# A change to a kernel

A Trainium2 kernel in raw Bass. Each change is traced through the code before it is run; then its result is given, and at the end why.

## The inputs

The reference program's inputs, by name, type and shape:

~~~text
dense_ctx: float32 [2048, 16]
ids: int32 [2048, 27]
tbl_0: float32 [1250, 128]
tbl_1: float32 [1250, 128]
tbl_2: float32 [125000, 128]
tbl_3: float32 [1250, 128]
tbl_4: float32 [1000, 128]
tbl_5: float32 [1000, 128]
tbl_6: float32 [12500, 128]
tbl_7: float32 [1250, 128]
tbl_8: float32 [1000, 128]
tbl_9: float32 [12500, 128]
tbl_10: float32 [1000, 128]
tbl_11: float32 [1000, 128]
tbl_12: float32 [12500, 128]
tbl_13: float32 [1250, 128]
tbl_14: float32 [1250, 128]
tbl_15: float32 [1250, 128]
tbl_16: float32 [12500, 128]
tbl_17: float32 [1000, 128]
tbl_18: float32 [12500, 128]
tbl_19: float32 [12500, 128]
tbl_20: float32 [1000, 128]
tbl_21: float32 [12500, 128]
tbl_22: float32 [1250, 128]
tbl_23: float32 [1000, 128]
tbl_24: float32 [1000, 128]
tbl_25: float32 [1000, 128]
tbl_26: float32 [12500, 128]
W_top1: float32 [367, 512]
b_top1: float32 [512]
W_top2: float32 [512, 256]
b_top2: float32 [256]
W_top3: float32 [256, 1]
~~~

## The kernel

This version passes the check below.

~~~python
import concourse.bass as bass
from concourse import mybir
from contextlib import ExitStack
import numpy as np
P = 128
FEATURES = 27
DIM = 128
DENSE = 16
HALVES = 2
MACRO = HALVES * P
N_ONE_HOT = 9
def feature_order(table_rows):
    smallest = sorted(range(len(table_rows)), key=lambda f: (table_rows[f], f))[:N_ONE_HOT]
    one_hot = sorted(smallest)
    return [f for f in range(len(table_rows)) if f not in one_hot], one_hot
def pair_rows(order):
    rows = []
    for j in range(1, len(order)):
        for i in range(j):
            lo, hi = min(order[i], order[j]), max(order[i], order[j])
            rows.append(hi * (hi - 1) // 2 + lo)
    return rows
def build(nc, dense, ids, ids_t, tables, w1, b1, w2, b2, w3, out):
    f32, f32r, i32 = mybir.dt.float32, mybir.dt.float32r, mybir.dt.int32
    ALU, ACT = mybir.AluOpType, mybir.ActivationFunctionType
    batch = ids.shape[0]
    MACROS = batch // MACRO
    gathered, one_hot = feature_order([t.shape[0] for t in tables])
    NG, NO = len(gathered), len(one_hot)
    CHUNKS = 8
    ROWS_P = tables[one_hot[0]].shape[0] // CHUNKS
    HID1, HID2 = w2.shape
    NI = FEATURES - 1
    BLOCK = 32
    NJ = FEATURES - 1
    QUADS = P // 4
    BANK = 512
    BANKS = 2
    QB = QUADS // BANKS
    PAIRS = FEATURES * NJ // 2
    K1 = PAIRS + DENSE + 1
    KC = -(-K1 // P)
    K_LAST = K1 - (KC - 1) * P
    N1, N2 = HID1 // P, HID2 // P
    XP, OHR = 4, 8
    TB = -(-NG // 4)
    UPM = 2 * TB + NO
    GROUPS = ([(0, 1)] if NO % 2 else []) + [(k, 2) for k in range(NO % 2, NO, 2)]
    STEPS = [(k, n, c) for k, n in GROUPS for c in range(CHUNKS)]
    OPM = len(STEPS)
    AHEAD = GROUPS[1][0]
    MIDDLE = 2 * OHR
    HEAD = OHR
    EARLY = GROUPS[len(GROUPS) // 2][0]
    EARLY = GROUPS[len(GROUPS) // 2][0]
    ACT_PACKS = 18
    STAGES = 4
    EARLY_ROWS = 4 * (TB - 1)
    ID_PARTS = [(0, GROUPS[0][1]), (GROUPS[1][0], GROUPS[2][0]), (GROUPS[2][0], NO)]
    assert N2 == 2 and OPM % OHR == 0 and QB * NJ <= BANK and QUADS == BLOCK
    ctx = ExitStack()
    with ctx:
        def sb(name, shape, dt=f32):
            return ctx.enter_context(nc.sbuf_tensor(name, shape, dt))
        def sem(name):
            return ctx.enter_context(nc.semaphore(name))
        ident = sb("ident", [P, P])
        first_row = sb("first_row", [P, 1])
        table_hi = [sb(f"table_hi{k}", [P, CHUNKS, DIM], f32r) for k in range(NO)]
        table_lo = [sb(f"table_lo{k}", [P, CHUNKS, DIM], f32r) for k in range(NO)]
        index = [sb(f"index{h}", [P, FEATURES], i32) for h in range(HALVES)]
        rows = [sb(f"rows{h}", [P, NG * DIM]) for h in range(HALVES)]
        id_rows = sb("id_rows", [P, NO, MACRO], i32)
        id_steps = sb("id_steps", [P, NO, MACRO])
        hot = [sb(f"hot{s}", [P, 2, MACRO], f32r) for s in range(OHR)]
        waiting = sb("waiting", [P, NO, P])
        emb = [sb(f"emb{h}", [P, QUADS, 4, FEATURES]) for h in range(HALVES)]
        byj = sb("byj", [P, HALVES, NJ, BLOCK])
        free = [emb[1][:, :, :, :].rearrange("p q s f -> p (q s f)")[:, i * CHUNKS * DIM:(i + 1) * CHUNKS * DIM]
                for i in range(STAGES - 1)]
        free += [byj[:, :, :, :].rearrange("p h j i -> p (h j i)")[:, 0:CHUNKS * DIM]]
        stage = [f.rearrange("p (c d) -> p c d", c=CHUNKS) for f in free]
        feats = sb("feats", [P, HALVES, K1])
        feats_t = sb("feats_t", [P, KC, MACRO])
        w1_sb = sb("w1_sb", [P, KC, HID1])
        w2_sb = sb("w2_sb", [P, N1, HID2])
        b2_sb = sb("b2_sb", [P, N2])
        w3_sb = sb("w3_sb", [P, N2])
        h1 = sb("h1", [P, N1, MACRO])
        h2 = sb("h2", [P, N2, MACRO])
        ones = sb("ones", [P, 1])
        weighed_h2 = sb("weighed_h2", [P, MACRO])
        y_row = sb("y_row", [1, MACRO])
        look = [ctx.enter_context(nc.psum_tensor(f"look{i}", [P, BANK], f32)) for i in range(XP)]
        prod = ctx.enter_context(nc.psum_tensor("prod", [P, BANKS, BANK], f32))
        mlp = [ctx.enter_context(nc.psum_tensor(f"mlp{i}", [P, BANK], f32)) for i in range(2)]
        half_banks = [[mlp[1], mlp[0]], [look[0], look[1]]]
        zeroed = sem("zeroed")
        consts_made = sem("consts_made")
        pads_set = sem("pads_set")
        weights_in = sem("weights_in")
        stage_in = [sem(f"stage_in{s}") for s in range(STAGES)]
        hi_made = sem("hi_made")
        lo_made = sem("lo_made")
        index_in = [sem(f"index_in{h}") for h in range(HALVES)]
        gather_open = sem("gather_open")
        rows_in = [sem(f"rows_in{h}") for h in range(HALVES)]
        last_rows_in = [sem(f"last_rows_in{h}") for h in range(HALVES)]
        first_ids_in = [sem(f"first_ids_in{i}") for i in range(len(ID_PARTS) - 1)]
        ids_in = sem("ids_in")
        steps_made = sem("steps_made")
        hot_made = sem("hot_made")
        hot_used = sem("hot_used")
        turned_rows = sem("turned_rows")
        look_read = sem("look_read")
        joined = sem("joined")
        prod_full = sem("prod_full")
        blocks_turned = sem("blocks_turned")
        pairs_packed = sem("pairs_packed")
        last_packed = sem("last_packed")
        dense_in = sem("dense_in")
        turned_full = sem("turned_full")
        turned_read = sem("turned_read")
        l1_full, l1_read = sem("l1_full"), sem("l1_read")
        l2_full, l2_read = sem("l2_full"), sem("l2_read")
        h2_half_weighed = sem("h2_half_weighed")
        h2_weighed = sem("h2_weighed")
        l3_full, l3_read = sem("l3_full"), sem("l3_read")
        y_out = sem("y_out")
        N_WEIGHTS = KC + 4
        block = ctx.enter_context(nc.Block())
        def is_first(m):
            return isinstance(m, int) and m == 0
        def uses(m):
            return NO + m * UPM
        def rows_at(m, h):
            return 0 if h == 0 else TB if is_last(m) else TB + EARLY
        def table_at(k):
            return TB + k if k < EARLY else 2 * TB + k
        def use_before(m, v):
            if v >= XP:
                return uses(m) + (v - XP + 1)
            if is_first(m):
                return max(k for k in range(NO) if k % XP == v % XP) + 1
            return uses(m - 1) + (max(x for x in range(UPM) if x % XP == v % XP) + 1)
        def is_last(m):
            return isinstance(m, int) and m == MACROS - 1
        def over_macros(engine, body, last_body=None):
            body(0)
            body(1)
            with engine.Fori(2, MACROS - 1) as m:
                body(m)
            (last_body or body)(MACROS - 1)
        @block.sync
        def _(sp):
            def load_index(m, h):
                if not is_first(m):
                    sp.wait_ge(turned_rows, (m - 1) * (2 * TB) + (h + 1) * TB)
                sp.dma_start(index[h][:, :], ids[bass.ds(m * MACRO + h * P, P), :]).then_inc(index_in[h], 16)
            def load_first_ids(i):
                first, last = ID_PARTS[i]
                sp.dma_start(id_rows[0:ROWS_P, first:last, :],
                             ids_t[0:1, first:last, :].broadcast_to([ROWS_P, last - first, MACRO])).then_inc(
                                 first_ids_in[i] if i < len(ID_PARTS) - 1 else ids_in, 16)
            def load_ids(m):
                sp.wait_ge(steps_made, m + (len(ID_PARTS) - 1))
                sp.dma_start(id_rows[0:ROWS_P, :, :],
                             ids_t[bass.ds(m, 1), :, :].broadcast_to([ROWS_P, NO, MACRO])).then_inc(ids_in, 16)
            def load_stage(k):
                if k >= STAGES:
                    sp.wait_ge(lo_made, k - STAGES + 1)
                sp.dma_start(stage[k % STAGES][0:ROWS_P, :, :],
                             tables[one_hot[k]].rearrange("(p c) d -> p c d", c=CHUNKS)
                             ).then_inc(stage_in[k % STAGES], 16)
            def load_weights():
                for c in range(KC):
                    n = P if c < KC - 1 else K_LAST - 1
                    sp.dma_start(w1_sb[0:n, c, :], w1[c * P:c * P + n, :]).then_inc(weights_in, 16)
                sp.dma_start(w1_sb[K_LAST - 1:K_LAST, KC - 1, :], b1).then_inc(weights_in, 16)
                sp.dma_start(w2_sb[:, :, :], w2.rearrange("(c p) n -> p c n", p=P)).then_inc(weights_in, 16)
                sp.dma_start(b2_sb[:, :], b2).then_inc(weights_in, 16)
                sp.dma_start(w3_sb[:, :], w3).then_inc(weights_in, 16)
            def store_y(u, halves=0):
                sp.wait_ge(l3_read, u + halves)
                sp.dma_start(out[bass.ds((u - 1) * MACRO, MACRO), :].rearrange("b o -> o b"),
                             y_row[0:1, :]).then_inc(y_out, 16)
            def macro(m, ids=True):
                if ids:
                    load_ids(m + 2)
                load_index(m + 1, 0)
                if not isinstance(m, int) or m >= 2:
                    store_y(m - 1)
                load_index(m + 1, 1)
            load_index(0, 0)
            load_stage(0)
            load_first_ids(0)
            load_stage(1)
            load_stage(2)
            load_first_ids(1)
            load_index(0, 1)
            load_stage(3)
            load_first_ids(2)
            for k in range(4, NO):
                load_stage(k)
            load_ids(1)
            load_weights()
            macro(0)
            macro(1)
            with sp.Fori(2, MACROS - 2) as m:
                macro(m)
            macro(MACROS - 2, ids=False)
            store_y(MACROS - 2)
            store_y(MACROS - 1)
            store_y(MACROS, halves=1)
            sp.wait_ge(y_out, 16 * MACROS)
        @block.gpsimd
        def _(pool):
            nc.gpsimd.memset(ident[:, :], 0.0).then_inc(zeroed, 1)
            nc.gpsimd.iota(first_row[:, :], pattern=[[0, 1]], base=0, channel_multiplier=CHUNKS,
                           allow_small_or_imprecise_dtypes=True).then_inc(consts_made, 1)
            pool.wait_ge(zeroed, 1)
            nc.gpsimd.affine_select(out=ident[:, :], in_=ident[:, :], compare_op=ALU.not_equal, fill=1.0,
                                    base=0, pattern=[[-1, P]], channel_multiplier=1).then_inc(consts_made, 1)
            def gather_macro(m):
                for h in range(HALVES):
                    pool.wait_ge(index_in[h], m * 16 + 16)
                    if not is_first(m):
                        pool.wait_ge(turned_rows, (m - 1) * (2 * TB) + (h + 1) * TB)
                    pool.sem_inc(gather_open, 1)
                    for g, f in enumerate(gathered):
                        nc.gpsimd.indirect_dma_start(
                            out=rows[h][:, g * DIM:(g + 1) * DIM], out_offset=None, in_=tables[f],
                            in_offset=bass.IndirectOffsetOnAxis(ap=index[h][:, f:f + 1], axis=0),
                        ).then_inc(rows_in[h] if g < EARLY_ROWS else last_rows_in[h], 16)
            over_macros(pool, gather_macro)
        @block.tensor
        def _(pe):
            pe.wait_ge(consts_made, 2)
            pe.wait_ge(pads_set, 3)
            def open_look(m, v):
                pe.wait_ge(look_read, use_before(m, v))
                return look[v % XP]
            def turn_rows(m, h):
                pe.wait_ge(rows_in[h], (m + 1) * (16 * EARLY_ROWS))
                for t in range(TB):
                    if t == TB - 1:
                        pe.wait_ge(last_rows_in[h], (m + 1) * (16 * (NG - EARLY_ROWS)))
                    bank = open_look(m, rows_at(m, h) + t)
                    for g in range(min(4, NG - 4 * t)):
                        at = (4 * t + g) * DIM
                        last = nc.tensor.transpose(bank[:, g * P:(g + 1) * P], rows[h][:, at:at + DIM], ident[:, :])
                    last.then_inc(turned_rows, 1)
            def look_up(m, open_bank, first_table, last_table):
                for x, (k, n, c) in enumerate(STEPS):
                    if not first_table <= k < last_table:
                        continue
                    if c == 0:
                        bank = [open_bank(k + i) for i in range(n)]
                        if is_first(m):
                            pe.wait_ge(lo_made, k + n)
                    pe.wait_ge(hot_made, m * OPM + (x + 1))
                    for i in range(n):
                        seen = hot[x % OHR][0:ROWS_P, i, :]
                        nc.tensor.matmul(bank[i][:, 0:MACRO], table_hi[k + i][0:ROWS_P, c, :], seen,
                                         start=(c == 0), stop=False)
                        last = nc.tensor.matmul(bank[i][:, 0:MACRO], table_lo[k + i][0:ROWS_P, c, :], seen,
                                                start=False, stop=(c == CHUNKS - 1))
                    last.then_inc(hot_used, 1)
            def first_bank_of(k):
                if k >= XP:
                    pe.wait_ge(look_read, k - XP + 1)
                return look[k % XP]
            def products(m, h, first_quad=0, last_quad=QUADS):
                if not (is_first(m) and h == 0) and first_quad == 0:
                    pe.wait_ge(blocks_turned, m * 2 + h)
                for q in range(first_quad, last_quad):
                    bank = prod[:, q // QB, 0:NJ * QB].rearrange("p (j q) -> p j q", q=QB)
                    for s in range(4):
                        last = nc.tensor.matmul(bank[BLOCK * s:BLOCK * s + NI, :, q % QB],
                                                emb[h][:, q, s, 0:NI], emb[h][:, q, s, 1:FEATURES],
                                                start=True, stop=True, tile_position=(0, BLOCK * s))
                if last_quad == QUADS:
                    last.then_inc(prod_full, 1)
            def turn_chunk(c, h, bank, at):
                n = min(P, K1 - c * P)
                return nc.tensor.transpose(bank[0:n, at:at + P], feats[:, h, c * P:c * P + n], ident[:, :])
            def unit1(bank, at, n, lo, hi):
                for c in range(KC):
                    k = P if c < KC - 1 else K_LAST
                    done = nc.tensor.matmul(bank[:, at:at + hi - lo], w1_sb[0:k, c, n * P:(n + 1) * P],
                                            feats_t[0:k, c, lo:hi], start=(c == 0), stop=(c == KC - 1))
                return done
            def unit2(bank, at, n, lo, hi):
                for c in range(N1):
                    done = nc.tensor.matmul(bank[:, at:at + hi - lo], w2_sb[:, c, n * P:(n + 1) * P],
                                            h1[:, c, lo:hi], start=(c == 0), stop=(c == N1 - 1))
                return done
            def turn_feats(u, first=False):
                pe.wait_ge(pairs_packed, u)
                pe.wait_ge(dense_in, u * 16)
                for c in range(KC):
                    if c == 2 and not first:
                        pe.wait_ge(l3_read, u - 1)
                    for h in range(HALVES):
                        last = turn_chunk(c, h, mlp[c // 2], (c % 2) * MACRO + h * P)
                    if c % 2 == 1 or c == KC - 1:
                        last.then_inc(turned_full, 1)
            def layer1(u):
                pe.wait_ge(turned_read, u * 2)
                for n in range(N1):
                    last = unit1(mlp[n // 2], (n % 2) * MACRO, n, 0, MACRO)
                    if n % 2 == 1:
                        last.then_inc(l1_full, 1)
            def layer2(u):
                pe.wait_ge(l1_read, u * 2)
                for n in range(N2):
                    last = unit2(mlp[0], n * MACRO, n, 0, MACRO)
                last.then_inc(l2_full, 1)
            def layer3(u):
                pe.wait_ge(h2_weighed, u)
                nc.tensor.matmul(mlp[1][0:1, 0:MACRO], ones[:, :], weighed_h2[:, :],
                                 start=True, stop=True).then_inc(l3_full, 1)
            def turn_half(h):
                pe.wait_ge(pairs_packed, MACROS + h)
                if h == 1:
                    pe.wait_ge(last_packed, 1)
                pe.wait_ge(dense_in, MACROS * 16)
                for c in range(KC):
                    last = turn_chunk(c, h, half_banks[h][0], c * P)
                last.then_inc(turned_full, 1)
            def layer1_half(h):
                pe.wait_ge(turned_read, (MACROS - 1) * 2 + (h + 1))
                for n in range(N1):
                    last = unit1(half_banks[h][1], n * P, n, h * P, (h + 1) * P)
                last.then_inc(l1_full, 1)
            def layer2_half(h):
                pe.wait_ge(l1_read, (MACROS - 1) * 2 + (h + 1))
                for n in range(N2):
                    last = unit2(half_banks[h][0], n * P, n, h * P, (h + 1) * P)
                last.then_inc(l2_full, 1)
            def layer3_half(h):
                pe.wait_ge(l2_read, MACROS + h)
                for c in range(N2):
                    last = nc.tensor.matmul(half_banks[h][1][0:1, 0:P], w3_sb[:, c:c + 1], h2[:, c, h * P:(h + 1) * P],
                                            start=(c == 0), stop=(c == N2 - 1))
                last.then_inc(l3_full, 1)
            def open_tile1(m):
                pe.wait_ge(look_read, uses(m) + (rows_at(m, 1) + TB))
                pe.wait_ge(joined, m + 1)
            def macro(m):
                first = is_first(m)
                turn_rows(m, 0)
                if not isinstance(m, int) or m >= 2:
                    layer3(m - 1)
                look_up(m + 1, lambda k: open_look(m, table_at(k)), 0, AHEAD)
                pe.wait_ge(look_read, uses(m) + TB)
                products(m, 0)
                if not first:
                    turn_feats(m, isinstance(m, int) and m == 1)
                look_up(m + 1, lambda k: open_look(m, table_at(k)), AHEAD, EARLY)
                if not first:
                    if isinstance(m, int):
                        pe.wait_ge(weights_in, 16 * N_WEIGHTS)
                    layer1(m)
                turn_rows(m, 1)
                if not first:
                    layer2(m)
                look_up(m + 1, lambda k: open_look(m, table_at(k)), EARLY, NO)
                open_tile1(m)
                products(m, 1)
            def last_macro(m):
                turn_rows(m, 0)
                layer3(m - 1)
                pe.wait_ge(look_read, uses(m) + TB)
                products(m, 0, 0, QUADS // 2)
                turn_feats(m)
                products(m, 0, QUADS // 2, QUADS)
                layer1(m)
                turn_rows(m, 1)
                layer2(m)
                turn_half(0)
                open_tile1(m)
                products(m, 1)
                pe.wait_ge(turned_read, (MACROS - 1) * 2 + 1)
                layer3(m)
                layer1_half(0)
                turn_half(1)
                layer1_half(1)
                pe.wait_ge(l3_read, m)
                layer2_half(0)
                layer2_half(1)
                layer3_half(0)
                layer3_half(1)
            look_up(0, first_bank_of, 0, NO)
            over_macros(pe, macro, last_macro)
        def pack(copy, halves, j):
            at = j * (j - 1) // 2
            return copy(feats[:, halves[0]:halves[1], at:at + j], byj[:, halves[0]:halves[1], j - 1, 0:j])
        @block.scalar
        def _(act):
            def load_dense(m):
                if not is_first(m):
                    act.wait_ge(turned_full, m * 2)
                act.dma_start(feats[:, :, PAIRS:PAIRS + DENSE],
                              dense[bass.ds(m * MACRO, MACRO), :].rearrange("(h p) e -> p h e", p=P)
                              ).then_inc(dense_in, 16)
            def round_tables(k, n):
                for t in range(k, k + n):
                    act.wait_ge(stage_in[t % STAGES], 16 * (t // STAGES + 1))
                    nc.scalar.copy(table_hi[t][0:ROWS_P, :, :], stage[t % STAGES][0:ROWS_P, :, :]).then_inc(hi_made, 1)
            def copy_turned(m, h):
                for t in range(TB):
                    n = min(4, NG - 4 * t)
                    act.wait_ge(turned_rows, m * (2 * TB) + (h * TB + t + 1))
                    nc.scalar.copy(emb[h][:, :, :, 4 * t:4 * t + n].rearrange("p q s f -> p f s q"),
                                   look[(rows_at(m, h) + t) % XP][:, 0:n * P].rearrange("p (f s q) -> p f s q", s=4, q=QUADS)
                                   ).then_inc(look_read, 1)
            def copy_looked_up(m, bank_of, first_table, last_table):
                if first_table == 0 and not is_first(m):
                    act.wait_ge(joined, m)
                    act.wait_ge(prod_full, m * 2 - 1)
                for g, (k, n) in enumerate(GROUPS):
                    if not first_table <= k < last_table:
                        continue
                    if is_first(m) and g + 2 < len(GROUPS):
                        round_tables(*GROUPS[g + 2])
                    act.wait_ge(hot_used, m * OPM + (g + 1) * CHUNKS)
                    for i in range(k, k + n):
                        bank = look[bank_of(i) % XP]
                        nc.scalar.copy(emb[0][:, :, :, NG + i].rearrange("p q s -> p s q"),
                                       bank[:, 0:P].rearrange("p (s q) -> p s q", s=4))
                        nc.scalar.copy(waiting[:, i, :], bank[:, P:MACRO]).then_inc(look_read, 1)
            def relu1(u):
                for i in range(2):
                    act.wait_ge(l1_full, u * 2 + (i - 1))
                    nc.scalar.activation(h1[:, 2 * i:2 * i + 2, :].rearrange("p n b -> p (n b)"),
                                         mlp[i][:, :], ACT.Relu).then_inc(l1_read, 1)
            def relu2(u):
                if not (isinstance(u, int) and u == 1):
                    act.wait_ge(h2_weighed, u - 1)
                act.wait_ge(l2_full, u)
                for n in range(N2):
                    done = nc.scalar.activation(h2[:, n, :], mlp[0][:, n * MACRO:(n + 1) * MACRO], ACT.Relu,
                                                bias=b2_sb[:, n:n + 1])
                done.then_inc(l2_read, 1)
            def relu1_half(h):
                act.wait_ge(l1_full, (MACROS - 1) * 2 + (h + 1))
                nc.scalar.activation(h1[:, :, h * P:(h + 1) * P],
                                     half_banks[h][1][:, 0:N1 * P].rearrange("p (n b) -> p n b", n=N1),
                                     ACT.Relu).then_inc(l1_read, 1)
            def relu2_half(h):
                act.wait_ge(h2_weighed, MACROS - 1)
                act.wait_ge(l2_full, MACROS + h)
                for n in range(N2):
                    done = nc.scalar.activation(h2[:, n, h * P:(h + 1) * P], half_banks[h][0][:, n * P:(n + 1) * P],
                                                ACT.Relu, bias=b2_sb[:, n:n + 1])
                done.then_inc(l2_read, 1)
            def macro(m):
                first = is_first(m)
                copy_turned(m, 0)
                if not first:
                    load_dense(m)
                copy_looked_up(m + 1, table_at, 0, EARLY)
                if not first:
                    relu1(m)
                copy_turned(m, 1)
                if not first:
                    if isinstance(m, int):
                        act.wait_ge(weights_in, 16 * N_WEIGHTS)
                    relu2(m)
                copy_looked_up(m + 1, table_at, EARLY, NO)
            def last_macro(m):
                copy_turned(m, 0)
                load_dense(m)
                relu1(m)
                copy_turned(m, 1)
                relu2(m)
                act.wait_ge(blocks_turned, MACROS * 2)
                for j in range(ACT_PACKS, NJ + 1):
                    done = pack(nc.scalar.copy, (1, 2), j)
                done.then_inc(last_packed, 1)
                relu1_half(0)
                relu1_half(1)
                relu2_half(0)
                relu2_half(1)
            load_dense(0)
            for group in GROUPS[:2]:
                round_tables(*group)
            copy_looked_up(0, lambda k: k, 0, NO)
            over_macros(act, macro, last_macro)
        @block.vector
        def _(dve):
            nc.vector.memset(prod[:, :, :], 0.0).then_inc(pads_set, 1)
            nc.vector.memset(feats[:, :, K1 - 1:K1], 1.0).then_inc(pads_set, 1)
            nc.vector.memset(ones[:, :], 1.0).then_inc(pads_set, 1)
            dve.wait_ge(consts_made, 2)
            def compare_from(tables, made):
                first, last = tables
                nc.vector.tensor_scalar(id_steps[0:ROWS_P, first:last, :], id_rows[0:ROWS_P, first:last, :],
                                        first_row[0:ROWS_P, 0:1], None, ALU.subtract).then_inc(steps_made, 1)
                dve.wait_ge(steps_made, made)
            def make_first_steps(i):
                if i < len(ID_PARTS) - 1:
                    dve.wait_ge(first_ids_in[i], 16)
                else:
                    dve.wait_ge(ids_in, 16)
                compare_from(ID_PARTS[i], i + 1)
            def make_steps(m):
                dve.wait_ge(ids_in, m * 16 + 16)
                dve.wait_ge(hot_made, m * OPM)
                compare_from((0, NO), m + len(ID_PARTS))
            def make_rest(k, n):
                for t in range(k, k + n):
                    dve.wait_ge(hi_made, t + 1)
                    nc.vector.tensor_tensor(table_lo[t][0:ROWS_P, :, :], stage[t % STAGES][0:ROWS_P, :, :],
                                            table_hi[t][0:ROWS_P, :, :].bitcast(f32),
                                            ALU.subtract).then_inc(lo_made, 1)
            def make_hot(m, first_step, last_step):
                for x in range(first_step, last_step):
                    k, n, c = STEPS[x]
                    if is_first(m) and c == 0:
                        make_rest(k, n)
                        for i, (first, _) in enumerate(ID_PARTS):
                            if k == first:
                                make_first_steps(i)
                    if not (is_first(m) and x < OHR):
                        dve.wait_ge(hot_used, m * OPM + (x - OHR + 1))
                    nc.vector.tensor_scalar(hot[x % OHR][0:ROWS_P, 0:n, :], id_steps[0:ROWS_P, k:k + n, :],
                                            float(c), None, ALU.is_equal).then_inc(hot_made, 1)
            def copy_feats_t(u):
                dve.wait_ge(turned_full, u * 2 - 1)
                nc.vector.tensor_copy(feats_t[:, 0:2, :].rearrange("p c b -> p (c b)"), mlp[0][:, :]).then_inc(turned_read, 1)
                dve.wait_ge(turned_full, u * 2)
                nc.vector.tensor_copy(feats_t[0:K_LAST, 2, :], mlp[1][0:K_LAST, 0:MACRO]).then_inc(turned_read, 1)
            def copy_half(h):
                dve.wait_ge(turned_full, (MACROS - 1) * 2 + (h + 1))
                bank = half_banks[h][0]
                nc.vector.tensor_copy(feats_t[:, 0:2, h * P:(h + 1) * P],
                                      bank[:, 0:2 * P].rearrange("p (c b) -> p c b", c=2))
                nc.vector.tensor_copy(feats_t[0:K_LAST, 2, h * P:(h + 1) * P],
                                      bank[0:K_LAST, 2 * P:3 * P]).then_inc(turned_read, 1)
            def turn_blocks(m, h):
                dve.wait_ge(prod_full, m * 2 + (h + 1))
                if h == 0 and not is_first(m):
                    dve.wait_ge(pairs_packed, m)
                nc.vector.transpose(byj[:, h, :, :],
                                    prod[:, :, 0:NJ * QB].rearrange("p b (j q) -> p j b q", q=QB)
                                    ).then_inc(blocks_turned, 1)
            def pack_pairs(tiles, halves, end):
                dve.wait_ge(blocks_turned, tiles)
                for j in range(1, end):
                    done = pack(nc.vector.tensor_copy, halves, j)
                done.then_inc(pairs_packed, 1)
            def join_waiting(m):
                dve.wait_ge(look_read, uses(m))
                if not is_first(m):
                    dve.wait_ge(prod_full, m * 2)
                nc.vector.tensor_copy(emb[1][:, :, :, NG:FEATURES].rearrange("p q s f -> p f s q"),
                                      waiting[:, :, :].rearrange("p f (s q) -> p f s q", s=4)).then_inc(joined, 1)
            def weigh_h2(u):
                dve.wait_ge(l2_read, u)
                nc.vector.tensor_scalar(weighed_h2[:, :], h2[:, 0, :], w3_sb[:, 0:1], None, ALU.mult
                                        ).then_inc(h2_half_weighed, 1)
                dve.wait_ge(h2_half_weighed, u)
                nc.vector.scalar_tensor_tensor(weighed_h2[:, :], h2[:, 1, :], w3_sb[:, 1:2], weighed_h2[:, :],
                                               ALU.mult, ALU.add).then_inc(h2_weighed, 1)
            def copy_y(u, first=False):
                if not first:
                    dve.wait_ge(y_out, u * 16 - 16)
                dve.wait_ge(l3_full, u)
                nc.vector.tensor_copy(y_row[0:1, :], mlp[1][0:1, 0:MACRO]).then_inc(l3_read, 1)
            def copy_half_y(h):
                dve.wait_ge(l3_full, MACROS + h)
                if h == 0:
                    dve.wait_ge(y_out, (MACROS - 1) * 16)
                nc.vector.tensor_copy(y_row[0:1, h * P:(h + 1) * P], half_banks[h][1][0:1, 0:P]).then_inc(l3_read, 1)
            def tile_starts(m):
                if not is_first(m):
                    turn_blocks(m - 1, 1)
                    pack_pairs(m * 2, (0, 2), NJ + 1)
                if not isinstance(m, int) or m >= 2:
                    copy_y(m - 1, isinstance(m, int) and m == 2)
                join_waiting(m)
                if not is_last(m):
                    make_hot(m + 1, HEAD, MIDDLE)
                if not is_first(m):
                    copy_feats_t(m)
            def macro(m, steps=True):
                tile_starts(m)
                turn_blocks(m, 0)
                make_hot(m + 1, MIDDLE, OPM)
                if not is_first(m):
                    weigh_h2(m)
                if steps:
                    make_steps(m + 2)
                    make_hot(m + 2, 0, HEAD)
            make_hot(0, 0, OPM)
            make_steps(1)
            make_hot(1, 0, HEAD)
            for m in range(3):
                macro(m)
            with dve.Fori(3, MACROS - 2) as m:
                macro(m)
            macro(MACROS - 2, steps=False)
            tile_starts(MACROS - 1)
            turn_blocks(MACROS - 1, 0)
            pack_pairs(MACROS * 2 - 1, (0, 1), NJ + 1)
            copy_half(0)
            weigh_h2(MACROS - 1)
            turn_blocks(MACROS - 1, 1)
            pack_pairs(MACROS * 2, (1, 2), ACT_PACKS)
            copy_y(MACROS - 1)
            copy_half(1)
            copy_half_y(0)
            copy_half_y(1)
def kernel(**inputs):
    import concourse.bacc as bacc
    from concourse.bass_utils import run_bass_kernel_spmd
    nc = bacc.Bacc("TRN2", target_bir_lowering=False, num_devices=1)
    arrays = {}
    def give(name, array):
        array = np.ascontiguousarray(array)
        arrays[f"in_{name}"] = array
        return nc.dram_tensor(f"in_{name}", array.shape, mybir.dt.from_np(array.dtype), kind="ExternalInput").ap()
    tables = [np.asarray(inputs[f"tbl_{f}"]) for f in range(FEATURES)]
    gathered, one_hot = feature_order([t.shape[0] for t in tables])
    w1 = np.asarray(inputs["W_top1"])
    pairs = FEATURES * (FEATURES - 1) // 2
    rows = pair_rows(gathered + one_hot) + list(range(pairs, w1.shape[0]))
    ids = np.asarray(inputs["ids"])
    out = nc.dram_tensor("out_0", (ids.shape[0], 1), mybir.dt.float32, kind="ExternalOutput").ap()
    build(nc, give("dense", inputs["dense_ctx"]), give("ids", ids), give("ids_t", ids[:, one_hot].reshape(-1, MACRO, len(one_hot)).transpose(0, 2, 1)),
          [give(f"tbl_{f}", t) for f, t in enumerate(tables)],
          give("w1", w1[rows]), give("b1", np.asarray(inputs["b_top1"]).reshape(1, -1)),
          give("w2", inputs["W_top2"]), give("b2", np.asarray(inputs["b_top2"]).reshape(-1, P).T),
          give("w3", np.asarray(inputs["W_top3"]).reshape(-1, P).T), out)
    return run_bass_kernel_spmd(nc, [arrays], core_ids=[0]).results[0]["out_0"]
~~~

## The check

Each version is built for the chip and then run in the instruction-level simulator with its race detector on. The run must end, and the outputs must be finite and agree with the reference within bounds. A version can fail by a data race, a semaphore race, a deadlock, NaN or inf, wrong values, a read of memory that it has not written, or a refusal by the build. The simulator fills memory that was never written with NaN and refuses most reads of bytes that still belong to an earlier tile. The race detector takes semaphore waits and drains, with what follows from them, as order. Queue order serves between TensorE's matmuls and transposes, except in the row-tile case below; on another engine it does not order a compute instruction's write after an earlier compute instruction's read, whatever the distance. It also counts as data races, when nothing orders them, two engines on one PSUM bank and 32-partition quadrant, reads included; two matmuls from different row tiles of one tiling mode into one bank and quadrant; and two Pool instructions in which different Q7 cores both read or both write the same 16 partitions, the cores being counted from each operand's start partition. A wait on an engine's compute instruction covers its earlier compute instructions. Most reads of SBUF or PSUM bytes last written under another tensor's name are refused, padding included.

## Change 1, to the kernel above

~~~diff
--- before.py
+++ after.py
@@ -94,7 +94,7 @@
         look = [ctx.enter_context(nc.psum_tensor(f"look{i}", [P, BANK], f32)) for i in range(XP)]
         prod = ctx.enter_context(nc.psum_tensor("prod", [P, BANKS, BANK], f32))
         mlp = [ctx.enter_context(nc.psum_tensor(f"mlp{i}", [P, BANK], f32)) for i in range(2)]
-        half_banks = [[mlp[1], mlp[0]], [look[0], look[1]]]
+        half_banks = [[mlp[1], mlp[0], look[2]], [look[0], look[1], look[3]]]
         zeroed = sem("zeroed")
         consts_made = sem("consts_made")
         pads_set = sem("pads_set")
@@ -336,7 +336,7 @@
             def layer2_half(h):
                 pe.wait_ge(l1_read, (MACROS - 1) * 2 + (h + 1))
                 for n in range(N2):
-                    last = unit2(half_banks[h][0], n * P, n, h * P, (h + 1) * P)
+                    last = unit2(half_banks[h][2], n * P, n, h * P, (h + 1) * P)
                 last.then_inc(l2_full, 1)
             def layer3_half(h):
                 pe.wait_ge(l2_read, MACROS + h)
@@ -376,20 +376,19 @@
                 turn_feats(m)
                 products(m, 0, QUADS // 2, QUADS)
                 layer1(m)
+                layer2(m)
                 turn_rows(m, 1)
-                layer2(m)
                 turn_half(0)
                 open_tile1(m)
                 products(m, 1)
-                pe.wait_ge(turned_read, (MACROS - 1) * 2 + 1)
+                pe.wait_ge(l2_read, m)
+                layer1_half(0)
                 layer3(m)
-                layer1_half(0)
                 turn_half(1)
+                layer2_half(0)
                 layer1_half(1)
-                pe.wait_ge(l3_read, m)
-                layer2_half(0)
+                layer3_half(0)
                 layer2_half(1)
-                layer3_half(0)
                 layer3_half(1)
             look_up(0, first_bank_of, 0, NO)
             over_macros(pe, macro, last_macro)
@@ -452,7 +451,7 @@
                 act.wait_ge(h2_weighed, MACROS - 1)
                 act.wait_ge(l2_full, MACROS + h)
                 for n in range(N2):
-                    done = nc.scalar.activation(h2[:, n, h * P:(h + 1) * P], half_banks[h][0][:, n * P:(n + 1) * P],
+                    done = nc.scalar.activation(h2[:, n, h * P:(h + 1) * P], half_banks[h][2][:, n * P:(n + 1) * P],
                                                 ACT.Relu, bias=b2_sb[:, n:n + 1])
                 done.then_inc(l2_read, 1)
             def macro(m):
@@ -479,10 +478,9 @@
                 for j in range(ACT_PACKS, NJ + 1):
                     done = pack(nc.scalar.copy, (1, 2), j)
                 done.then_inc(last_packed, 1)
-                relu1_half(0)
-                relu1_half(1)
-                relu2_half(0)
-                relu2_half(1)
+                for h in range(HALVES):
+                    relu1_half(h)
+                    relu2_half(h)
             load_dense(0)
             for group in GROUPS[:2]:
                 round_tables(*group)
@@ -609,8 +607,8 @@
             weigh_h2(MACROS - 1)
             turn_blocks(MACROS - 1, 1)
             pack_pairs(MACROS * 2, (1, 2), ACT_PACKS)
+            copy_half(1)
             copy_y(MACROS - 1)
-            copy_half(1)
             copy_half_y(0)
             copy_half_y(1)
 def kernel(**inputs):
~~~

### Trace

1. The hunks, with M = MACROS and m = M-1.
 - `half_banks` gains a third bank per half: look[2] and look[3].
 - `layer2_half` writes that third bank instead of mlp[1] / look[0].
 - In PE `last_macro`, `layer2(m)` moves before `turn_rows(m, 1)`. The wait `turned_read >= 2m+1` becomes `l2_read >= m`. `layer1_half(0)` moves before `layer3(m)`. The wait `l3_read >= m` goes. The tail order becomes turn_half(1), layer2_half(0), layer1_half(1), layer3_half(0), layer2_half(1), layer3_half(1).
 - `relu2_half` reads the third bank.
 - On ACT the order becomes relu1_half(0), relu2_half(0), relu1_half(1), relu2_half(1).
 - On DVE `copy_half(1)` precedes `copy_y(M-1)`.

2. Sizes. NO=9 and NG=18, so TB=5, UPM=19 and uses(m)=9+19m. The mlp indices and `relu1` imply N1=4, and N2=2 is asserted. `layer2_half` fills 256 fp32 columns of a 512-column bank. `layer1_half` fills 512 columns, exactly one bank. Both fit. The new operands are PE writing PSUM and ACT reading PSUM, which the Trainium skill's page "PSUM — Partial Sum Buffer" allows.

3. Are look[2] and look[3] free when `layer2_half` writes them? In the last macro, turn_rows(m,0) uses numbers 0..4, banks 0,1,2,3,0. turn_rows(m,1) uses rows_at=TB, numbers 5..9, banks 1,2,3,0,1. ACT's copy_turned reads each and increments look_read, ending at uses(m)+10. `open_tile1` waits `look_read >= uses(m) + (rows_at(m, 1) + TB)`, which is uses(m)+10. It precedes products(m,1) and every half-layer write. No look_up follows, so the banks are idle. The same wait covers look[0] for turn_half(1) and look[1] for layer1_half(1).

4. Early `layer2(m)`. It waits `l1_read >= 2m`, raised by both activations of relu1(m), then writes mlp[0]. Its reader, relu1 with i=0, is finished by then, and h1 is complete. On ACT, relu1(m) stands before copy_turned(m,1), so this wait needs nothing from the displaced turn_rows(m,1). ACT then runs copy_turned(m,1), fed by the PE's turn_rows(m,1), and then relu2(m) with `l2_full >= m`, already raised. No cycle here.

5. turn_half(0) writes mlp[1]. The previous reader is relu1(m) with i=1, covered by `l1_read >= 2m`, which the PE now waits for even earlier in its stream. The older reader copy_y(m-1) is covered by `l3_read >= u-1` in turn_feats. While turn_half(0) runs, relu2(m) may be reading mlp[0], a different bank.

6. layer1_half(0) writes mlp[0], last read by relu2(m). Previously the order came through layer3's wait on h2_weighed. Is it lost now that layer3 follows? The new line `pe.wait_ge(l2_read, m)` closes it: the increment sits on relu2's last activation and covers the first. The operand feats_t columns 0:P comes from copy_half(0), and layer1_half itself waits `turned_read >= 2m+1`. copy_feats_t gives 2 per macro, 2m in all, so copy_half(0) is the one that makes 2m+1.

7. layer3(m) writes mlp[1][0:1, 0:256], which copy_half(0) reads. The removed line was the explicit turned_read wait. layer1_half(0) now precedes layer3 on the PE and carries the same wait, 2m+1, so the read is still finished. `h2_weighed >= m` supplies weighed_h2.

8. The removed `l3_read >= m` protected copy_y(m)'s read of mlp[1] from the old layer2_half(0), which wrote mlp[1]. After the change, which PE instruction after layer3(m) names mlp[1]? turn_half(1) takes look[0]; layer2_half(0) look[2]; layer1_half(1) look[1]; layer3_half(0) mlp[0]; layer2_half(1) look[3]; layer3_half(1) look[1]. None names mlp[1], so copy_y may read it at any time after l3_full = m. Nothing is left for that wait to protect.

9. Bank reuse in the tail.
 - layer3_half(0) writes mlp[0][0:1], earlier read by relu1_half(0). layer2_half(0), earlier on the PE, waited `l1_read >= 2m+1`, which is that activation.
 - layer3_half(1) writes look[1], read by relu1_half(1). layer2_half(1) waits `l1_read >= 2m+2` first.
 - copy_half(1) reads look[0], which the PE does not write again; likewise relu2_half on look[2] and look[3].
 - copy_half_y(0) reads mlp[0] after l3_full = M, and later PE writes go to look[3] and look[1].
 No two engines meet in a bank.

10. SBUF reuse.
 - relu1_half(0) overwrites h1 columns 0:P, read by layer2(m). It waits `l1_full >= 2m+1` from layer1_half(0), later on the PE than layer2(m).
 - relu1_half(1) writes columns P:256, which layer2_half(0) does not read.
 - copy_half(1) writes feats_t columns P:256 after turned_full = 2m+2, raised after layer1(m) and layer1_half(0).
 - relu2_half(0) writes h2 columns 0:P. Its wait `h2_weighed >= MACROS - 1` covers weigh_h2(m)'s reads.
 - layer3_half(0) reads only columns 0:P while relu2_half(1) writes the others.
 - y_row: copy_y(m) waits for the earlier store; copy_half_y(0) waits `y_out >= (M-1)*16`, and store M-1 needs only l3_read = m, from copy_y(m), which precedes it on DVE.

11. Does the interleaved order deadlock? Followed one wait at a time:
 - turn_half(0) needs pairs_packed M, from DVE after turn_blocks(m,0).
 - DVE copy_half(0) needs turned_full 2m+1, from turn_half(0). weigh_h2(m) needs l2_read m, from relu2(m), which depends on nothing later.
 - products(m,1) needs blocks_turned 2m+1, available. DVE turn_blocks(m,1) then gives blocks_turned 2M, and both engines pack.
 - turn_half(1) needs pairs_packed M+1 and last_packed. ACT raises last_packed before any relu half, and DVE packs before copy_half(1).
 - layer2_half(0) needs relu1_half(0), which needs only l1_full 2m+1 from the earlier layer1_half(0).
 - layer1_half(1) needs copy_half(1), which now waits only for turn_half(1). copy_y(m) behind it waits for layer3(m), already issued.
 - relu2_half(0) needs l2_full M from layer2_half(0). relu1_half(1) needs layer1_half(1), which does not wait on ACT. layer3_half(0) needs relu2_half(0), ahead of it.
 - layer2_half(1) and layer3_half(1) follow in the same way.
 The chain ends.

12. Semaphore values. l1_full, l2_full and l3_full are raised by the PE alone, in issue order: 2m+1 then 2m+2; m, M, M+1; m, M, M+1. The skill's page "TensorE: Matmul & The Clock Gate" states that matmuls complete in program order. l1_read and l2_read come only from ACT, and each awaited value still names the same activation as before: l1_read 2m+1 is half 0, l2_read M is half 0. No wait can be met by a different increment.

13. Weighing. Every removed wait has either a substitute or no bank left to guard. The riskiest new access is layer1_half(0) writing mlp[0] ahead of layer3; `pe.wait_ge(l2_read, m)` closes it. Next come the look[2] / look[3] writes, closed by `open_tile1`. The values computed are unchanged. The forecast is that the version passes.

Verdict before the run: it passes the check (chance of passing: 95 in 100).

### Result

The version passed the check.

## Why change 1 passed

A near version failed with a data race:

~~~text
PsumBankConflict: PSUM bank conflict (core 0): PE WRITE(mlp0) and the earlier Activation READ(mlp0) both use PSUM bank 6, partitions 0-31, and nothing orders them: the earlier instruction is Activation instruction #269 and engine PE is only synchronized with Activation instructions through #267.
Prior Instruction I-3249 : ACT Activation out=[dt.float32@h2_set+256:[[512, 128], [1, 256]]] in=[dt.float32@mlp0_set+256:[[512, 128], [1, 256]], dt.float32@b2_sb_set+1:[[2, 128], [1, 1]], 1, 0] func=ActivationFunctionType.Relu  update:S[l2_read]++1
[cut]
~~~

From that version to this one:

~~~diff
--- before.py
+++ after.py
@@ -382,4 +382,5 @@
                 open_tile1(m)
                 products(m, 1)
+                pe.wait_ge(l2_read, m)
                 layer1_half(0)
                 layer3(m)
~~~

The weakest place is PE's `last_macro`. `layer1_half(0)` writes `half_banks[0][1]`, which is mlp[0], while `relu2(m)` on ACT reads mlp[0]. Before the change, `layer3(m)` stood ahead of `layer1_half(0)`. Its `pe.wait_ge(h2_weighed, u)` implied `l2_read`, because `weigh_h2` waits for it, so both relu2 activations were done.

With `layer1_half(0)` moved first, its own wait on `turned_read` does not help. DVE raises 2m+1 in `copy_half(0)`, which it issues before `weigh_h2(MACROS - 1)`. The added `pe.wait_ge(l2_read, m)` restores the order directly, since `done.then_inc(l2_read, 1)` sits on relu2's last activation.

The near version differs only by lacking that line. Its message shows an ACT Relu reading `mlp0_set+256` with `b2_sb_set+1` and `update:S[l2_read]`: the n=1 activation of `relu2`, #269, while PE is ordered only through #267. The PE instruction is not printed; it is likely `layer1_half(0)`.

The deciding rule is the check's, repeated by the message: two engines on one PSUM bank and 32-partition quadrant, reads included, must be ordered. The PSUM page says the same of the hardware, which raises `PSUM_COLLISION` when such accesses overlap in time. A chip run of either version is not run.

The dropped `l3_read` wait is harmless: no PE instruction after `layer3(m)` writes mlp[1].

The trace in hindsight. The forecast was right. Step 6 decided it: it asked whether the order through `h2_weighed` was lost and closed that with `pe.wait_ge(l2_read, m)`, the line whose absence raced in the near version. Step 8 correctly frees mlp[1] by listing the six later PE calls, on look[0], look[2], look[1], mlp[0], look[3] and look[1]. Recounted and holding: banks 1,2,3,0,1 for the second `turn_rows`, look_read `uses(m)+10`, and the values 2m+1, 2m+2, M and M+1. The pass settles, for the simulator, the deadlock question of step 11 and the look[2] and look[3] reuse of step 3. No step rested on left-out lines.

To carry over. When a matmul is moved ahead of an instruction whose wait happened to order an earlier reader of its PSUM bank, check that a wait that covers that reader's last instruction, directly or through another engine's wait, still precedes the write; a wait on another engine's copy issued before that dependency does not cover it.
